# A change to a kernel

A Trainium2 kernel in raw Bass. Each change is traced through the code before it is run; then its result is given, and at the end why.

## The inputs

From the reference program:

~~~python
kernel_name = 'mk_flamingo_gated_d2_seqx_r8_9a86ac'
~~~

The reference program's inputs, by name, type and shape:

~~~text
x: float32 [4, 256, 256]
ctx_512: float32 [4, 256, 64]
g_xattn: float32 [2]
g_ffn: float32 [2]
L0_xattn_W0: float32 [8, 64, 32]
L0_xattn_a_self0: float32 [8, 32]
L0_xattn_a_neigh0: float32 [8, 32]
L0_xattn_b0: float32 [8, 32]
L0_xattn_W1: float32 [8, 256, 32]
L0_xattn_a_self1: float32 [8, 32]
L0_xattn_a_neigh1: float32 [8, 32]
L0_xattn_b1: float32 [8, 32]
L0_ffn_gate_w: float32 [704, 256]
L0_ffn_up_w: float32 [704, 256]
L0_ffn_down_w: float32 [256, 704]
L0_ffn_gate_s: float32 [704]
L0_ffn_up_s: float32 [704]
L0_ffn_down_s: float32 [256]
L1_xattn_Wq: float32 [64, 64]
L1_xattn_Wk: float32 [64, 64]
L1_xattn_gamma_raw: float32 []
L1_ffn_gate_w: float32 [8, 256]
L1_ffn_w1: float32 [8, 512, 256]
L1_ffn_w2: float32 [8, 256, 512]
L1_ffn_w3: float32 [8, 512, 256]
~~~

## The kernel

This version passes the check below. Parts that the changes do not touch are left out, as marked.

~~~python
from contextlib import ExitStack
import concourse.bass as bass
from concourse import mybir
F32, I32, U32 = mybir.dt.float32, mybir.dt.int32, mybir.dt.uint32
ALU = mybir.AluOpType
ACT = mybir.ActivationFunctionType
AX = mybir.AxisListType
P = 128
B, N, C = 4, 256, 256
T = B * N // P
D = 64
H, FO = 8, 32
WX = H * FO + 2 * H
INTER = 704
IT = -(-INTER // P)
E, F = 8, 512
# ... lines 17 to 23 left out
HT = T // 2
HN = HT * P
EPS = 1e-5
BIG = 1e10
LEAD, ULPS, LOGIT = 2e4, 2.0 ** -21, 2000.0
def rows(ap):
# ... lines 30 to 32 left out
    flat = ap if len(ap.shape) == 1 else ap.rearrange("a b -> (a b)")
    return flat.rearrange("(a n) -> a n", a=1).to_broadcast([P, n])
def build(nc, x_in, ctx_in, ctxT_in, g_xattn, g_ffn, gamma, w0_in, w0T_in, b0_in, w1_in, w1T_in, a_in, b1_in,
          gw_in, uw_in, dw_in, gs_in, us_in, ds_in, wq_in, wk_in, rg_in, e1_in, e3_in, e2_in,
          out, force_general=False):
    xn3_dram = nc.dram_tensor("xn3_rows", [B * N, C], F32, kind="Internal").ap()
    ctx = ExitStack()
    with ctx:
        def sb(name, shape, dt=F32):
            return ctx.enter_context(nc.sbuf_tensor(name, shape, dt))
        def sem(name):
            return ctx.enter_context(nc.semaphore(name))
        PS = ctx.enter_context(nc.psum_tensor("PS", [P, 8, 512], F32))
        ident = sb("ident", [P, P])
        ones = sb("ones", [P, P])
        before = sb("before", [P, P])
# ... lines 49 to 55 left out
        ctx_s = sb("ctx_s", [P, T, D])
        ctxT = sb("ctxT", [D, B * N])
        w0x = sb("w0x", [D, WX])
        w1x = sb("w1x", [P, 2, WX])
        b0 = sb("b0", [P, 2])
        b1 = sb("b1", [P, C])
        gates = sb("gates", [P, 5])
        tg = sb("tg", [P, 5])
        cc = sb("cc", [P, 4])
        e1 = sb("e1", [P, E * 1024])
        e3 = sb("e3", [P, E * 1024])
        e2 = sb("e2", [P, E * 1024])
        gw = e1[:, 5 * 1024:5 * 1024 + 2 * INTER].rearrange("p (k n) -> p k n", k=2)
        uw = e3[:, 5 * 1024:5 * 1024 + 2 * INTER].rearrange("p (k n) -> p k n", k=2)
        dw = e2[:, 5 * 1024:5 * 1024 + IT * C].rearrange("p (k n) -> p k n", k=IT)
        gs = sb("gs", [P, IT])
        us = sb("us", [P, IT])
        hgs = sb("hgs", [P, IT])
        cgu = sb("cgu", [P, IT])
        dsr = sb("dsr", [P, C])
        wq = sb("wq", [D, D])
# ... lines 77 to 90 stand in the diff
        xnT = sb("xnT", [P, 2, 2, HN])
        th = sb("th", [P, 2, F])
        wbuf = sb("wbuf", [P, 2, F])
        hT = sb("hT", [P, IT, HN])
# ... lines 95 to 100 stand in the diff
        a2 = sb("a2", [P, T, N])
        top8 = sb("top8", [P, 2, 8])
        rs = sb("rs", [P, 3, HT])
        stat = sb("stat", [P, HT, 6])
        mv = sb("mv", [P, HT, 2])
# ... lines 106 to 124 stand in the diff
        idxf = sb("idxf", [P, T, 2])
        O = sb("O", [P, 2, T, E])
        Os = sb("Os", [P, T, E])
# ... lines 128 to 179 left out
        sim_copied = sem("sim_copied")
# ... lines 181 to 190 left out
        hotT_done = sem("hotT_done")
        hotT_copied = sem("hotT_copied")
        g0_done = sem("g0_done")
        g0_copied = sem("g0_copied")
        h0_done = sem("h0_done")
        h0_exp = sem("h0_exp")
        h0_ready = sem("h0_ready")
        feat_done = sem("feat_done")
        feat_copied = sem("feat_copied")
        out1_done = sem("out1_done")
        out1_read = sem("out1_read")
        out1_exp = sem("out1_exp")
        good_ready = sem("good_ready")
        graph_over = sem("graph_over")
        bad_counted = sem("bad_counted")
        flag_ready = sem("flag_ready")
# ... lines 207 to 242 left out
        y_done = sem("y_done")
        y_scaled = sem("y_scaled")
# ... lines 245 to 261 stand in the diff
        BATCH_STEPS = PRE_STEPS + MID_STEPS + POST_STEPS + 2 * H * HEAD_STEPS
        block = ctx.enter_context(nc.Block())
        @block.sync
        def _(sp):
            xv = x_in.rearrange("(t p) c -> p t c", p=P)
            sp.dma_start(x[:, 0:HT, :], xv[:, 0:HT, :]).then_inc(x_loaded[0], 16)
            sp.dma_start(ctxT[:, :], ctxT_in).then_inc(qk_loaded, 16)
            sp.dma_start(ctx_s[:, :, :], ctx_in.rearrange("(t p) d -> p t d", p=P)).then_inc(ctx_loaded, 16)
            sp.dma_start(w0x[:, 0:H * FO], w0_in).then_inc(gat_loaded, 16)
            sp.dma_start(w1x[:, :, 0:H * FO], w1_in.rearrange("(k p) n -> p k n", p=P)).then_inc(gat_loaded, 16)
            sp.dma_start(b0[:, :], b0_in).then_inc(gat_loaded, 16)
            sp.dma_start(b1[:, :], rows(b1_in)).then_inc(gat_loaded, 16)
# ... lines 274 to 282 left out
            sp.dma_start(dsr[:, :], rows(ds_in)).then_inc(ffn_loaded, 16)
            sp.dma_start(rg[:, :, :], rg_in.rearrange("(k p) n -> p k n", p=P)).then_inc(router_loaded, 16)
# ... lines 285 to 294 stand in the diff
                    load_expert(5)
                    load_expert(6)
                sp.wait_ge(x3_ready, h + 1)
                sp.dma_start(out.rearrange("(t p) c -> p t c", p=P)[:, h * HT:(h + 1) * HT, :],
                             xr[:, h * HT:(h + 1) * HT, :]).then_inc(out_stored, 16)
# ... lines 300 to 305 left out
        def _(pool):
            done = [0]
            def own(ins):
                done[0] += 1
                ins.then_inc(pool_done, 1)
                pool.wait_ge(pool_done, done[0])
            pool.memset(ones[:, :], 1.0).then_inc(consts, 1)
# ... lines 313 to 326 left out
            pool.memset(zc[:, 0:2 * C], 0.0).then_inc(consts, 1)
# ... lines 328 to 331 left out
            def gather(j, q):
                pool.tensor_copy(gidx[q][:, :], idsu[:, bass.ds(j, 1)]).then_inc(gidx_set, 1)
# ... lines 334 to 339 left out
            def scatter(j, q):
                pool.tensor_copy(sidx[q][:, :], idsu[:, bass.ds(j, 1)]).then_inc(sidx_set, 1)
# ... lines 342 to 344 left out
                pool.indirect_dma_start(
                    out=out, out_offset=bass.IndirectOffsetOnAxis(ap=sidx[q][:, 0:1], axis=0),
                    in_=yv[q], in_offset=None,
                    bounds_check=bound, oob_is_err=False, compute_op=ALU.add).then_inc(scattered[q], 16)
# ... lines 349 to 378 left out
        def _(act):
            copy = ACT.Copy
# ... lines 381 to 385 left out
            act.dma_start(avec, a_in.rearrange("l (k p) n -> p l k n", p=P)).then_inc(logits_loaded, 16)
            act.dma_start(w0T, w0T_in.rearrange("(k p) n -> p k n", p=P)).then_inc(logits_loaded, 16)
            act.dma_start(w1T, w1T_in.rearrange("(k p) n -> p k n", p=P)).then_inc(logits_loaded, 16)
            act.wait_ge(gates_loaded, 48)
            act.activation(tg[:, 0:4], gates[:, 0:4], ACT.Tanh)
            act.activation(tg[:, 4:5], gates[:, 4:5], ACT.Tanh, scale=0.5).then_inc(gates_tanh, 1)
            def sims(h):
                for q in range(2):
                    act.wait_ge(qk_done, q + 1)
                    act.activation(qk[0:D, q * 512:(q + 1) * 512].rearrange("p (a n) -> p a n", a=1),
                                   PS[0:D, q:q + 1, :], copy).then_inc(qk_copied, 1)
                for q in range(2):
                    act.wait_ge(qk_done, q + 3)
                    act.activation(zb[0:D, q * 512:(q + 1) * 512], PS[0:D, 2 + q, :], copy).then_inc(qk_copied, 1)
                for q in range(4):
                    act.wait_ge(sim_done, q + 1)
                    act.activation(sim[:, 2 * q:2 * q + 2, :], PS[:, q, :].rearrange("p (a n) -> p a n", a=2),
                                   copy, scale=1.0 / 16.0).then_inc(sim_copied, 1)
# ... lines 404 to 414 stand in the diff
                act.activation(a2[:, :, :], sim[:, :, :], ACT.Tanh, scale=0.5).then_inc(act_done, 1)
                act.wait_ge(act_done, 1)
                act.activation(a2[:, :, :], a2[:, :, :], copy, bias=1.0).then_inc(sig_ready, 1)
# ... lines 418 to 447 stand in the diff
                    start = b * BATCH_STEPS + 1
                    for at in (PRE_STEPS, PRE_STEPS + H * HEAD_STEPS + MID_STEPS):
                        with act.Fori(0, H) as hd:
                            act.wait_ge(sem_g, start + hd * HEAD_STEPS + (at + 6))
                            act.activation(gEa[:, 0, :], gEb[:, 0, :], ACT.Exp, bias=gnm[:, 0:1],
                                           accum_out=gsum[:, 0:1])
                            act.activation(gEa[:, 1, :], gEb[:, 1, :], ACT.Exp, bias=gnm[:, 1:2],
                                           accum_out=gsum[:, 1:2]).then_inc(sem_g, 1)
                        act.wait_ge(sem_g, start + (at + H * HEAD_STEPS + 2))
                        act.activation(gEb[:, :, :], gEa[:, :, :], ACT.Exp).then_inc(sem_g, 1)
                act.wait_ge(sem_g, 1 + 2 * BATCH_STEPS)
            def graph_check(h):
                act.wait_ge(flag_ready, h + 1)
# ... lines 461 to 463 left out
            def transposed(n):
                act.wait_ge(xnT_done, n + 1)
                if n >= 2:
                    act.wait_ge(ffn_u_done, IT * (n - 1))
                act.activation(xnT[:, n % 2, :, :], PS[:, 6:8, :], copy).then_inc(xnT_copied, 1)
            def ffn_norm(h):
                transposed(XT["ffn", h])
            def ffn_up(h, it):
# ... lines 472 to 478 left out
                act.activation(th[0:M, n % 2, :], PS[0:M, n % 2, :], ACT.Tanh,
                               scale=hgs[0:M, it:it + 1]).then_inc(ffn_tanh, 1)
            def router(h):
                transposed(XT["moe", h])
            steps = dict(sims=sims, logits=logits, sigmoids=sigmoids, graph_hot=graph_hot, graph_first=graph_first,
                         graph_hidden=graph_hidden, graph_feat=graph_feat, graph_out=graph_out,
                         graph_check=graph_check, ffn_norm=ffn_norm, ffn_up=ffn_up, router=router)
# ... lines 486 to 492 left out
            def copy_xgT(j, q):
                act.wait_ge(xgT_done, j + 1)
                act.activation(xgT[q], PS[:, 4, q * 256:(q + 1) * 256].rearrange("p (k n) -> p k n", k=2),
                               copy).then_inc(xgT_copied, 1)
# ... lines 497 to 499 left out
            def copy_hhT(j, q):
                act.wait_ge(hhT_done, j + 1)
                act.activation(hhT[q], PS[:, 5, :], copy).then_inc(hhT_copied, 1)
            def scale_y(j, q):
                act.wait_ge(y_done, j + 1)
                act.activation(yv[q], PS[:, 6 + q, 0:C], copy,
                               scale=coef[:, bass.ds(j, 1)]).then_inc(y_scaled, 1)
# ... lines 507 to 529 left out
        def _(dve):
            done = [0]
            def own(ins):
                done[0] += 1
                ins.then_inc(dve_done, 1)
                dve.wait_ge(dve_done, done[0])
# ... lines 536 to 541 left out
            def stats(src, n):
                for i in range(HT):
                    ins = dve.bn_stats(stat[:, i, :], src[:, i, :])
                own(ins)
                for i in range(HT):
# ... lines 547 to 555 stand in the diff
                k = (TOPK - 1) % 8
                for t in range(0, T, 2):
                    removed = [None, None]
                    for r in range(ROUNDS):
# ... lines 560 to 565 left out
                        for q in range(2):
# ... lines 567 to 571 left out
                            else:
                                dve.scalar_tensor_tensor(out=a2[:, t + q, :], in0=sim[:, t + q, :],
                                                         scalar=top8[:, q, k:k + 1], in1=a2[:, t + q, :],
                                                         op0=ALU.is_ge, op1=ALU.mult).then_inc(a2_ready, 1)
# ... lines 576 to 578 left out
            def search(n):
                for _ in range(n):
                    if rounds_done[0] < ROUNDS * T // 2:
                        if rounds_done[0] == 0:
                            dve.wait_ge(sig_ready, 1)
                        if rounds_done[0] and rounds_done[0] % ROUNDS == 0:
                            dve.wait_ge(a2_ready, 2 * (rounds_done[0] // ROUNDS))
                        next(searching)
                        rounds_done[0] += 1
            def graph_hot(h):
                if h == 0:
                    dve.wait_ge(consts, CONSTS)
# ... lines 591 to 614 stand in the diff
                dve.wait_ge(gates_tanh, 1)
                own(dve.tensor_scalar(cc[:, 0:1], tg[:, 4:5], 0.5, 0.5, ALU.mult, ALU.add))
                own(dve.tensor_scalar(cc[:, 1:2], cc[:, 0:1], -1.0, 1.0, ALU.mult, ALU.add))
                own(dve.tensor_tensor(cc[:, 2:3], cc[:, 1:2], tg[:, 1:2], ALU.mult))
                own(dve.tensor_scalar(cc[:, 3:4], cc[:, 0:1], tg[:, 1:2], 0.25, ALU.mult, ALU.mult))
                dve.wait_ge(ffn_loaded, 16 * 7)
                own(dve.tensor_scalar(hgs[:, :], gs[:, :], 0.5, None, ALU.mult))
                own(dve.tensor_tensor(cgu[:, :], hgs[:, :], us[:, :], ALU.mult))
# ... lines 623 to 634 stand in the diff
                dve.wait_ge(st0_copied, 1)
                n = HT * 2 * H
                own(dve.scalar_tensor_tensor(out=gsm[:, 0:n].rearrange("p (t n) -> p t n", t=HT),
# ... lines 638 to 656 stand in the diff
                g = general[h]
                dve.memset(gnm[:, :], 0.0).then_inc(g, 1)
                def step(at, ins):
                    ins.then_inc(g, 1)
                def heads(start, at, b):
                    with dve.Fori(0, H) as hd:
                        k = start + hd * HEAD_STEPS + at
# ... lines 664 to 669 left out
                        for m in range(2):
                            ins = dve.tensor_scalar(gEa[:, m, :], PS[:, 6, 0:N],
                                                    gfeat[:, m, bass.ds(hd + H * FO, 1)], None, ALU.add)
                        ins.then_inc(g, 1)
                        dve.wait_ge(g, k + 3)
                        dve.scalar_tensor_tensor(out=gEb[:, :, :], in0=gEa[:, :, :], scalar=0.2, in1=gEa[:, :, :],
                                                 op0=ALU.mult, op1=ALU.max).then_inc(g, 1)
# ... lines 677 to 683 stand in the diff
                        dve.wait_ge(g, k + 7)
                        dve.reciprocal(grs[:, :], gsum[:, :]).then_inc(g, 1)
                        dve.wait_ge(g, k + 9)
                        dve.tensor_copy(gEb[:, :, :], PS[:, 7, :].rearrange("p (a b) -> p a b", a=2)).then_inc(g, 1)
                        dve.wait_ge(g, k + 11)
                        for m in range(2):
                            ins = dve.tensor_scalar(gout[:, m, bass.ds(hd * FO, FO)],
                                                    PS[:, 6, m * FO:(m + 1) * FO], grs[:, m:m + 1], None, ALU.mult)
                        ins.then_inc(g, 1)
                with dve.Fori(0, 2) as b:
                    start = b * BATCH_STEPS + 1
                    dve.wait_ge(g, start)
                    dve.tensor_copy(gctxT[:, :], ctxT[:, bass.ds(b * N + h * HN, N)]).then_inc(g, 1)
                    dve.wait_ge(g, start + 2)
                    dve.tensor_copy(gfeat[:, :, :], PS[:, 6:8, 0:WX]).then_inc(g, 1)
# ... lines 699 to 706 left out
                    dve.tensor_scalar(gEa[:, :, :], gEb[:, :, :], -1.0, None, ALU.add).then_inc(g, 1)
# ... lines 708 to 714 left out
                    dve.tensor_copy(gfeat[:, :, :], PS[:, 6:8, 0:WX]).then_inc(g, 1)
                    heads(start, PRE_STEPS + H * HEAD_STEPS + MID_STEPS, b)
                    k = start + (PRE_STEPS + 2 * H * HEAD_STEPS + MID_STEPS)
                    dve.wait_ge(g, k)
                    dve.tensor_tensor(gout[:, :, :], gout[:, :, :], b1[:, :].unsqueeze(1).to_broadcast([P, 2, C]),
                                      ALU.add).then_inc(g, 1)
                    dve.wait_ge(g, k + 1)
                    dve.tensor_scalar(gEa[:, :, :], gout[:, :, :], 0.0, None, ALU.min).then_inc(g, 1)
# ... lines 723 to 734 stand in the diff
                    general_path(h)
                add_graph(h)
            def normalise(h, n):
                stats(half(xr, h), n)
                for i in range(HT):
                    ins = dve.tensor_scalar(xn[:, i, :], xr[:, h * HT + i, :], mv[:, i, 0:1], rstd[:, i:i + 1],
                                            ALU.subtract, ALU.mult)
                return ins
            def ffn_norm(h):
                if h == 1:
                    dve.wait_ge(xnT_done, 1)
                normalise(h, LN["ffn", h]).then_inc(xn_ready, 1)
            def ffn_up(h, it):
# ... lines 748 to 750 left out
                own(dve.scalar_tensor_tensor(out=wbuf[0:M, n % 2, :], in0=th[0:M, n % 2, :], scalar=1.0,
                                             in1=PS[0:M, n % 2, :], op0=ALU.add, op1=ALU.mult))
                dve.wait_ge(ffn_u_done, n + 1)
                if h == 1:
                    dve.wait_ge(down_done, 1)
                dve.scalar_tensor_tensor(out=hT[0:M, it, :], in0=wbuf[0:M, n % 2, :], scalar=cgu[0:M, it:it + 1],
                                         in1=PS[0:M, 2 + n % 2, :], op0=ALU.mult, op1=ALU.mult)\
# ... lines 758 to 769 stand in the diff
                stats(half(xr, h), LN["attn", h])
                own(dve.tensor_scalar(rs[:, 0, :], rstd[:, :], cc[:, 2:3], None, ALU.mult))
                own(dve.scalar_tensor_tensor(out=rs[:, 1, :], in0=mv[:, :, 0], scalar=-1.0, in1=rs[:, 0, :],
                                             op0=ALU.mult, op1=ALU.mult))
                own(dve.tensor_scalar(rs[:, 2, :], rs[:, 0, :], 1.0, None, ALU.add))
                for i in range(HT):
                    ins = dve.tensor_scalar(xr[:, h * HT + i, :], xr[:, h * HT + i, :], rs[:, 2, i:i + 1],
# ... lines 777 to 779 left out
                xh = half(xr, h).rearrange("p t c -> p (t c)")
# ... lines 781 to 784 left out
            def router(h):
# ... lines 786 to 790 left out
                normalise(h, LN["moe", h]).then_inc(xn_ready, 1)
                dve.wait_ge(scores_done, h + 1)
                dve.tensor_copy(half(sc, h), PS[:, 6, 0:HT * E].rearrange("p (t e) -> p t e", t=HT))\
                   .then_inc(scores_read, 1)
                dve.wait_ge(scores_read, h + 1)
                for t in range(h * HT, (h + 1) * HT):
                    ins = dve.max(out=mx8[:, t, :], in_=sc[:, t, :])
                own(ins)
# ... lines 799 to 805 stand in the diff
            for stage in SCHEDULE:
                name, *at = stage
                if name in steps:
                    steps[name](*at)
                search(FILL.get(stage, 0))
# ... lines 811 to 815 left out
            dve.tensor_tensor(Os[:, :, :], O[:, 0], O[:, 1], ALU.add).then_inc(onehots_ready, 1)
# ... lines 817 to 847 left out
            dve.tensor_scalar(eoff[:, :], eblk[:, :], float(E - 1), 1024.0, ALU.min, ALU.mult).then_inc(eoff_ready, 1)
# ... lines 849 to 873 left out
            dve.tensor_tensor(idsu[:, :], PS[:, 6, NL:2 * NL], lst[:, :], ALU.add).then_inc(list_ready, 1)
            def gate(j, me):
                dve.wait_ge(silu_tanh, j + 1)
                dve.scalar_tensor_tensor(out=wbuf[:, me, :], in0=th[:, me, :], scalar=1.0, in1=PS[:, me, :],
                                         op0=ALU.add, op1=ALU.mult).then_inc(w_ready, 1)
                dve.wait_ge(w_ready, j + 1)
                dve.wait_ge(up3_done, j + 1)
                dve.tensor_tensor(hh[me], wbuf[:, me, :], PS[:, 2 + me, :], ALU.mult).then_inc(gated, 1)
# ... lines 882 to 892 left out
        def _(pe):
            def sims(h):
# ... lines 895 to 900 left out
                for t in range(T):
                    b = t // 2
                    mm = pe.matmul(PS[:, t // 2, (t % 2) * N:(t % 2 + 1) * N], qk[0:D, t * P:(t + 1) * P],
                                   zb[0:D, b * N:(b + 1) * N], start=True, stop=True)
                    if t % 2:
# ... lines 906 to 921 stand in the diff
                for b in range(2):
# ... lines 923 to 943 stand in the diff
                for i in range(HT):
# ... lines 945 to 951 stand in the diff
                pe.wait_ge(feat_copied, HT * (h + 1))
# ... lines 953 to 961 stand in the diff
                g = general[h]
                def heads(start, at):
                    with pe.Fori(0, H) as hd:
                        k = start + hd * HEAD_STEPS + at
                        pe.wait_ge(g, k + 1)
                        for m in range(2):
                            mm = pe.matmul(PS[:, 6, m * P:(m + 1) * P], ones[:, :], gD[:, m, :], start=True, stop=True)
# ... lines 969 to 981 left out
                with pe.Fori(0, 2) as b:
# ... lines 983 to 997 left out
                    for m in range(2):
                        for kk in range(2):
                            mm = pe.matmul(PS[:, 6 + m, 0:WX], gout[:, kk, m * P:(m + 1) * P], w1x[:, kk, :],
                                           start=(kk == 0), stop=(kk == 1))
                    mm.then_inc(g, 1)
                    heads(start, PRE_STEPS + H * HEAD_STEPS + MID_STEPS)
# ... lines 1004 to 1010 stand in the diff
                    general_path(h)
            def turn_tokens(n):
                pe.wait_ge(xn_ready, n + 1)
                for i in range(HT):
                    for k in range(2):
                        mm = pe.transpose(PS[:, 6 + k, i * P:(i + 1) * P], xn[:, i, k * P:(k + 1) * P], ident[:, :])
                mm.then_inc(xnT_done, 1)
            def ffn_norm(h):
                turn_tokens(XT["ffn", h])
                pe.wait_ge(xnT_copied, XT["ffn", h] + 1)
                if h == 0:
                    pe.wait_ge(ffn_loaded, 16 * 7)
                    pe.wait_ge(sim_copied, 4)
            def ffn_up(h, it):
# ... lines 1025 to 1033 left out
            def ffn_down(h):
                pe.wait_ge(ffn_h_ready, IT * (h + 1))
# ... lines 1036 to 1044 left out
            def attn(h):
# ... lines 1046 to 1058 left out
            def router(h):
# ... lines 1060 to 1067 left out
            steps = dict(sims=sims, logits=logits, graph_hot=graph_hot, graph_first=graph_first,
                         graph_hidden=graph_hidden, graph_feat=graph_feat, graph_out=graph_out,
                         graph_check=graph_check, ffn_norm=ffn_norm, ffn_up=ffn_up, ffn_down=ffn_down, attn=attn,
                         router=router)
# ... lines 1072 to 1092 left out
            pe.matmul(PS[:, 7, 0:1], ones[:, :], one8[:, 0:1], start=True, stop=True).then_inc(list_done, 1)
# ... lines 1094 to 1123 left out
            at = expert(0)
# ... lines 1125 to 1128 left out
            def pair(i, first=False):
                for q in range(2):
                    j = i * 2 + (1 + q)
                    me, other = (q + 1) % 2, q
                    at = expert(j)
# ... lines 1134 to 1197 left out
~~~

## The check

Each version is built for the chip and then run in the instruction-level simulator with its race detector on. The run must end, and the outputs must be finite and agree with the reference within bounds. A version can fail by a data race, a semaphore race, a deadlock, NaN or inf, wrong values, a read of memory that it has not written, or a refusal by the build. The simulator fills memory that was never written with NaN and refuses most reads of bytes that still belong to an earlier tile.

## Change 1, to the kernel above

~~~diff
--- before.py
+++ after.py
@@ -77,14 +77,14 @@
         wk = sb("wk", [D, D])
         rg = sb("rg", [P, 2, E])
         xr = x
-        mask = e1[:, 7 * 1024:8 * 1024].rearrange("p (t c) -> p t c", t=HT)
-        hot = e3[:, 7 * 1024:8 * 1024].rearrange("p (t c) -> p t c", t=HT)
-        hotT = e2[:, 7 * 1024:8 * 1024].rearrange("p (b m c) -> p b m c", b=2, m=2)
-        g0T = sb("g0T", [D, HN])
-        h0T = sb("h0T", [P, 2, HN])
-        feat = sb("feat", [P, HT, WX])
+        at = (7 * 1024, 3 * 1024)
+        mask = [e1[:, a:a + 1024].rearrange("p (t c) -> p t c", t=HT) for a in at]
+        hot = [e3[:, a:a + 1024].rearrange("p (t c) -> p t c", t=HT) for a in at]
+        hotT = [e2[:, a:a + 1024].rearrange("p (b m c) -> p b m c", b=2, m=2) for a in at]
+        g0T = [sb("g0T", [D, HN]), e3[0:D, 4 * 1024:4 * 1024 + HN]]
+        h0T = [sb("h0T", [P, 2, HN]), e2[:, 4 * 1024:5 * 1024].rearrange("p (k n) -> p k n", k=2)]
+        feat = [sb("feat", [P, HT, WX]), sb("feat1", [P, HT, WX])]
         st0 = sb("st0", [P, T, 2 * H])
-        za = sb("za", [P, HT * C])
         zb = sb("zb", [P, HT * C])
         zc = sb("zc", [P, HT * C])
         xn = sb("xn", [P, HT, C])
@@ -95,6 +95,7 @@
         w0T = wbuf[:, 0, 0:2 * D].rearrange("p (k n) -> p k n", k=2)
         avec = wbuf[:, 0, 2 * D:2 * D + 4 * 2 * H].rearrange("p (l k n) -> p l k n", l=2, k=2)
         w1T = wbuf[:, 1, :].rearrange("p (k n) -> p k n", k=2)
+        z = [zb, zc]
         qk = zc
         sim = sb("sim", [P, T, N])
         work = sb("work", [P, 2, N])
@@ -106,19 +107,20 @@
         veps = sb("veps", [P, HT])
         rstd = sb("rstd", [P, HT])
         top = sb("top", [P, HT, 8])
-        good = sb("good", [P, HT + 2 * HT * 2 * H])
+        lead = sb("lead", [P, 2, HT])
+        good = sb("good", [P, 2, HT + 2 * HT * 2 * H])
         gsm = sb("gsm", [P, 2 * HT * 2 * H])
-        gmin = sb("gmin", [P, 2])
+        gmin = sb("gmin", [P, 2, 2])
         flag = sb("flag", [P, 2], I32)
         gctxT = sb("gctxT", [D, N])
-        gfeat = feat[:, 0:2, :]
+        gfeat = feat[0][:, 0:2, :]
         gD = sb("gD", [P, 2, P])
-        gEa = h0T[:, 0, :].rearrange("p (a n) -> p a n", a=2)
-        gEb = h0T[:, 1, :].rearrange("p (a n) -> p a n", a=2)
+        gEa = h0T[0][:, 0, :].rearrange("p (a n) -> p a n", a=2)
+        gEb = h0T[0][:, 1, :].rearrange("p (a n) -> p a n", a=2)
         gnm = sb("gnm", [P, 2])
         gsum = sb("gsum", [P, 2])
         grs = sb("grs", [P, 2])
-        gout = feat[:, 2:4, 0:C]
+        gout = feat[0][:, 2:4, 0:C]
         sc = sb("sc", [P, T, E])
         mx8 = sb("mx8", [P, T, 8])
         ix8 = sb("ix8", [P, T, 8], U32)
@@ -245,17 +247,17 @@
         sidx_set = sem("sidx_set")
         scattered = [sem(f"scattered{q}") for q in range(2)]
         CONSTS = 11
-        LN = {("graph", 0): 0, ("ffn", 0): 1, ("graph", 1): 2, ("ffn", 1): 3,
+        BANK = (6, 4)
+        LN = {("graph", 0): 0, ("graph", 1): 1, ("ffn", 0): 2, ("ffn", 1): 3,
               ("attn", 0): 4, ("moe", 0): 5, ("attn", 1): 6, ("moe", 1): 7}
         XT = {("ffn", 0): 0, ("ffn", 1): 1, ("moe", 0): 2, ("moe", 1): 3}
-        SCHEDULE = ([("sims", 0), ("logits", 0), ("graph_hot", 0), ("graph_first", 0), ("graph_hidden", 0),
-                     ("graph_feat", 0), ("sigmoids", 0),
-                     ("graph_out", 0), ("graph_check", 0), ("ffn_norm", 0)]
-                    + [s for it, g in enumerate(["graph_hot", "graph_first", "graph_hidden", "graph_feat",
-                                                 "graph_out", "graph_check"])
-                       for s in [("ffn_up", 0, it), (g, 1)]]
-                    + [("ffn_down", 0), ("ffn_norm", 1), ("ffn_up", 1, 0), ("ffn_up", 1, 1),
-                       ("attn", 0), ("ffn_up", 1, 2), ("ffn_up", 1, 3), ("router", 0),
+        SCHEDULE = ([("sims", 0), ("graph_hot", 0), ("graph_first", 0), ("logits", 0), ("graph_hot", 1),
+                     ("graph_hidden", 0), ("graph_first", 1), ("graph_feat", 0), ("graph_hidden", 1),
+                     ("graph_out", 0), ("graph_feat", 1), ("sigmoids", 0), ("graph_check", 0), ("graph_out", 1),
+                     ("ffn_norm", 0), ("graph_check", 1)]
+                    + [("ffn_up", 0, it) for it in range(2)] + [("ffn_norm", 1)]
+                    + [("ffn_up", 0, it) for it in range(2, IT)] + [("ffn_down", 0), ("ffn_up", 1, 0),
+                       ("ffn_up", 1, 1), ("ffn_up", 1, 2), ("attn", 0), ("ffn_up", 1, 3), ("router", 0),
                        ("ffn_up", 1, 4), ("ffn_up", 1, 5), ("ffn_down", 1), ("attn", 1), ("router", 1)])
         HEAD_STEPS = 12
         PRE_STEPS, MID_STEPS, POST_STEPS = 3, 7, 5
@@ -285,10 +287,11 @@
             def load_expert(e):
                 for w, src in ((e1, e1_in), (e3, e3_in), (e2, e2_in)):
                     sp.dma_start(w[:, e * 1024:(e + 1) * 1024], src[e]).then_inc(experts_loaded, 16)
-            for e in range(5):
+            for e in range(3):
                 load_expert(e)
             sp.wait_ge(graph_over, 2)
-            load_expert(7)
+            for e in (3, 4, 7):
+                load_expert(e)
             for h in range(2):
                 if h == 1:
                     sp.wait_ge(down_done, 2)
@@ -404,11 +407,11 @@
             def logits(h):
                 act.wait_ge(gat_loaded, 16 * 4)
                 act.wait_ge(wa_done, 1)
-                act.activation(w0x[:, H * FO:WX], PS[0:D, 5, 0:2 * H], copy)
-                act.activation(w1x[:, :, H * FO:WX], PS[:, 5, 2 * H:6 * H].rearrange("p (k n) -> p k n", k=2),
+                act.activation(w0x[:, H * FO:WX], PS[0:D, 0, 0:2 * H], copy)
+                act.activation(w1x[:, :, H * FO:WX], PS[:, 0, 2 * H:6 * H].rearrange("p (k n) -> p k n", k=2),
                                copy).then_inc(wa_copied, 1)
                 act.wait_ge(st0_done, 1)
-                act.activation(st0[:, :, :], PS[:, 4, 0:T * 2 * H].rearrange("p (t n) -> p t n", t=T),
+                act.activation(st0[:, :, :], PS[:, 1, 0:T * 2 * H].rearrange("p (t n) -> p t n", t=T),
                                copy).then_inc(st0_copied, 1)
             def sigmoids(h):
                 act.wait_ge(sim_copied, 4)
@@ -418,30 +421,23 @@
             def graph_hot(h):
                 for b in range(2):
                     act.wait_ge(hotT_done, 2 * h + b + 1)
-                    if h == 1:
-                        act.wait_ge(out1_done, 1)
-                    act.activation(hotT[:, b, :, :], PS[:, 6 + b, :].rearrange("p (m n) -> p m n", m=2),
+                    act.activation(hotT[h][:, b, :, :], PS[:, BANK[h] + b, :].rearrange("p (m n) -> p m n", m=2),
                                    copy).then_inc(hotT_copied, 1)
             def graph_first(h):
                 act.wait_ge(g0_done, h + 1)
-                if h == 1:
-                    act.wait_ge(h0_done, 1)
-                act.activation(g0T[:, :], PS[0:D, 6, :], copy).then_inc(g0_copied, 1)
+                act.activation(g0T[h][:, :], PS[0:D, BANK[h], :], copy).then_inc(g0_copied, 1)
             def graph_hidden(h):
                 act.wait_ge(h0_done, h + 1)
                 for k in range(2):
-                    ins = act.activation(zb[:, k * HN:(k + 1) * HN], PS[:, 6 + k, :], ACT.Exp, bias=b0[:, k:k + 1])
+                    ins = act.activation(z[h][:, k * HN:(k + 1) * HN], PS[:, BANK[h] + k, :], ACT.Exp, bias=b0[:, k:k + 1])
                 ins.then_inc(h0_exp, 1)
             def graph_feat(h):
                 for i in range(HT):
                     act.wait_ge(feat_done, HT * h + i + 1)
-                    if h == 1:
-                        act.wait_ge(out1_done, 1)
-                        act.wait_ge(good_ready, 1)
-                    act.activation(feat[:, i, :], PS[:, 6 + i % 2, 0:WX], copy).then_inc(feat_copied, 1)
+                    act.activation(feat[h][:, i, :], PS[:, BANK[h] + i % 2, 0:WX], copy).then_inc(feat_copied, 1)
             def graph_out(h):
                 act.wait_ge(out1_done, h + 1)
-                act.activation(zb[:, :], PS[:, 6:8, :].rearrange("p b n -> p (b n)"), ACT.Exp).then_inc(out1_exp, 1)
+                act.activation(z[h][:, :], PS[:, BANK[h]:BANK[h] + 2, :].rearrange("p b n -> p (b n)"), ACT.Exp).then_inc(out1_exp, 1)
             def general_path(h):
                 sem_g = general[h]
                 with act.Fori(0, 2) as b:
@@ -547,9 +543,9 @@
                     ins = dve.bn_aggr(mv[:, i, :], stat[:, i, :])
                 own(ins)
                 dve.tensor_scalar(veps[:, :], mv[:, :, 1], EPS, None, ALU.add).then_inc(var_ready, 1)
-                if n:
-                    search(1)
+                search(FILL.get(("deviation", n), 0))
                 dve.wait_ge(rstd_ready, n + 1)
+            FILL = {}
             def half(t, h):
                 return t[:, h * HT:(h + 1) * HT, :]
             def thresholds():
@@ -591,24 +587,22 @@
                 dve.wait_ge(x_loaded[h], 16)
                 stats(half(x, h), LN["graph", h])
                 for i in range(HT):
-                    ins = dve.tensor_scalar(za[:, i * C:(i + 1) * C], x[:, h * HT + i, :], mv[:, i, 0:1],
+                    ins = dve.tensor_scalar(mask[h][:, i, :], x[:, h * HT + i, :], mv[:, i, 0:1],
                                             rstd[:, i:i + 1], ALU.subtract, ALU.mult)
                 own(ins)
-                own(dve.tensor_scalar(mask[:, :, :].rearrange("p a b -> p (a b)"), za[:, :], 1.0, BIG,
-                                      ALU.subtract, ALU.mult))
-                for i in range(HT):
-                    ins = dve.max(out=top[:, i, :], in_=mask[:, i, :])
+                flat = mask[h].rearrange("p a b -> p (a b)")
+                own(dve.tensor_scalar(flat, flat, 1.0, BIG, ALU.subtract, ALU.mult))
+                for i in range(HT):
+                    ins = dve.max(out=top[:, i, :], in_=mask[h][:, i, :])
                 own(ins)
-                if h == 1:
-                    dve.wait_ge(hotT_done, 2)
-                for i in range(HT):
-                    ins = dve.tensor_scalar(hot[:, i, :], mask[:, i, :], top[:, i, 0:1], None, ALU.is_ge)
+                for i in range(HT):
+                    ins = dve.tensor_scalar(hot[h][:, i, :], mask[h][:, i, :], top[:, i, 0:1], None, ALU.is_ge)
                     ins.then_inc(hot_ready, 1)
-                own(dve.scalar_tensor_tensor(out=good[:, 4:8], in0=top[:, :, 0], scalar=-1.0,
+                own(dve.scalar_tensor_tensor(out=lead[:, 0, :], in0=top[:, :, 0], scalar=-1.0,
                                              in1=top[:, :, 0], op0=ALU.mult, op1=ALU.max))
-                own(dve.tensor_scalar(good[:, 8:12], good[:, 4:8], ULPS, LEAD, ALU.mult, ALU.add))
-                own(dve.tensor_tensor(good[:, 4:8], top[:, :, 0], top[:, :, 1], ALU.subtract))
-                own(dve.tensor_tensor(good[:, 0:4], good[:, 4:8], good[:, 8:12], ALU.is_gt))
+                dve.tensor_tensor(lead[:, 1, :], top[:, :, 0], top[:, :, 1], ALU.subtract)
+                own(dve.tensor_scalar(lead[:, 0, :], lead[:, 0, :], ULPS, LEAD, ALU.mult, ALU.add))
+                own(dve.tensor_tensor(good[:, h, 0:HT], lead[:, 1, :], lead[:, 0, :], ALU.is_gt))
                 if h == 0:
                     setup()
             def setup():
@@ -623,12 +617,10 @@
                 dve.tensor_scalar(dsr[:, :], dsr[:, :], tg[:, 2:3], None, ALU.mult).then_inc(scales_ready, 1)
             def graph_hidden(h):
                 dve.wait_ge(h0_exp, h + 1)
-                own(dve.tensor_scalar(za[:, :], zb[:, :], 1.0, 1.0, ALU.min, ALU.subtract))
-                if h == 1:
-                    dve.wait_ge(feat_done, HT)
+                own(dve.tensor_scalar(z[h][:, :], z[h][:, :], 1.0, 1.0, ALU.min, ALU.subtract))
                 for k in range(2):
-                    ins = dve.scalar_tensor_tensor(out=h0T[:, k, :], in0=PS[:, 6 + k, :], scalar=b0[:, k:k + 1],
-                                                   in1=za[:, k * HN:(k + 1) * HN], op0=ALU.add, op1=ALU.max)
+                    ins = dve.scalar_tensor_tensor(out=h0T[h][:, k, :], in0=PS[:, BANK[h] + k, :],
+                                                   scalar=b0[:, k:k + 1], in1=z[h][:, k * HN:(k + 1) * HN], op0=ALU.add, op1=ALU.max)
                 ins.then_inc(h0_ready, 1)
             def graph_feat(h):
                 dve.wait_ge(feat_copied, HT * (h + 1))
@@ -638,19 +630,20 @@
                                              in0=half(st0, h), scalar=-1.0, in1=half(st0, h),
                                              op0=ALU.mult, op1=ALU.max))
                 own(dve.scalar_tensor_tensor(out=gsm[:, n:2 * n].rearrange("p (t n) -> p t n", t=HT),
-                                             in0=feat[:, :, H * FO:WX], scalar=-1.0, in1=feat[:, :, H * FO:WX],
+                                             in0=feat[h][:, :, H * FO:WX], scalar=-1.0, in1=feat[h][:, :, H * FO:WX],
                                              op0=ALU.mult, op1=ALU.max))
-                own(dve.tensor_scalar(good[:, HT:HT + 2 * n], gsm[:, :], LOGIT, None, ALU.is_le))
-                own(dve.tensor_reduce(gmin[:, 0:1], good[:, :], AX.X, ALU.min))
-                dve.tensor_scalar(gmin[:, 1:2], gmin[:, 0:1], -1.0, 1.0 if not force_general else 2.0,
+                own(dve.tensor_scalar(good[:, h, HT:HT + 2 * n], gsm[:, :], LOGIT, None, ALU.is_le))
+                own(dve.tensor_reduce(gmin[:, h, 0:1], good[:, h, :], AX.X, ALU.min))
+                dve.tensor_scalar(gmin[:, h, 1:2], gmin[:, h, 0:1], -1.0, 1.0 if not force_general else 2.0,
                                   ALU.mult, ALU.add).then_inc(good_ready, 1)
             def graph_out(h):
                 dve.wait_ge(out1_exp, h + 1)
-                own(dve.tensor_scalar(za[:, :], zb[:, :], 1.0, 1.0, ALU.min, ALU.subtract))
-                own(dve.tensor_tensor(za[:, :], PS[:, 6:8, :].rearrange("p b n -> p (b n)"), za[:, :], ALU.max))
+                own(dve.tensor_scalar(z[h][:, :], z[h][:, :], 1.0, 1.0, ALU.min, ALU.subtract))
+                own(dve.tensor_tensor(z[h][:, :], PS[:, BANK[h]:BANK[h] + 2, :].rearrange("p b n -> p (b n)"),
+                                      z[h][:, :], ALU.max))
             def add_graph(h):
                 xh = half(xr, h).rearrange("p t c -> p (t c)")
-                dve.scalar_tensor_tensor(out=xh, in0=za[:, :], scalar=tg[:, 0:1], in1=xh,
+                dve.scalar_tensor_tensor(out=xh, in0=z[h][:, :], scalar=tg[:, 0:1], in1=xh,
                                          op0=ALU.mult, op1=ALU.add).then_inc(graph_over, 1)
                 dve.wait_ge(graph_over, h + 1)
             def general_path(h):
@@ -677,7 +670,7 @@
                         dve.wait_ge(g, k + 4)
                         dve.tensor_tensor(gEb[:, :, :].rearrange("p a b -> p (a b)"),
                                           gEb[:, :, :].rearrange("p a b -> p (a b)"),
-                                          mask[:, :, :].rearrange("p a b -> p (a b)")[:, bass.ds(b * (2 * N), 2 * N)],
+                                          mask[h].rearrange("p a b -> p (a b)")[:, bass.ds(b * (2 * N), 2 * N)],
                                           ALU.add).then_inc(g, 1)
                         dve.wait_ge(g, k + 5)
                         dve.tensor_reduce(gnm[:, :], gEb[:, :, :], AX.X, ALU.max, negate=True).then_inc(g, 1)
@@ -723,12 +716,12 @@
                     dve.wait_ge(g, k + 3)
                     dve.tensor_scalar(gEa[:, :, :], gEb[:, :, :], -1.0, None, ALU.add).then_inc(g, 1)
                     dve.wait_ge(g, k + 4)
-                    dve.tensor_tensor(za[:, bass.ds(b * (2 * C), 2 * C)].rearrange("p (a c) -> p a c", a=2),
+                    dve.tensor_tensor(z[h][:, bass.ds(b * (2 * C), 2 * C)].rearrange("p (a c) -> p a c", a=2),
                                       gEa[:, :, :], gout[:, :, :], ALU.max).then_inc(g, 1)
                 dve.wait_ge(g, 1 + 2 * BATCH_STEPS)
             def graph_check(h):
                 dve.wait_ge(bad_counted, h + 1)
-                dve.tensor_scalar(flag[:, h:h + 1], PS[:, 5, 0:1], 1.0, None, ALU.min).then_inc(flag_ready, 1)
+                dve.tensor_scalar(flag[:, h:h + 1], PS[:, 3, 0:1], 1.0, None, ALU.min).then_inc(flag_ready, 1)
                 dve.wait_ge(flag_ready, h + 1)
                 r = dve.value_load(flag[0:1, h:h + 1], min_val=0, max_val=1)
                 with dve.If(r):
@@ -758,12 +751,12 @@
                    .then_inc(ffn_h_ready, 1)
             def ffn_down(h):
                 dve.wait_ge(down_done, h + 1)
-                dve.tensor_tensor(za[:, :].rearrange("p (t c) -> p t c", t=HT),
+                dve.tensor_tensor(z[h][:, :].rearrange("p (t c) -> p t c", t=HT),
                                   PS[:, 4:6, :].rearrange("p b (t c) -> p (b t) c", t=2),
                                   dsr[:, :].unsqueeze(1).to_broadcast([P, HT, C]), ALU.mult).then_inc(down_read, 1)
                 dve.wait_ge(down_read, h + 1)
                 own(dve.tensor_tensor(half(xr, h).rearrange("p t c -> p (t c)"),
-                                      half(xr, h).rearrange("p t c -> p (t c)"), za[:, :], ALU.add))
+                                      half(xr, h).rearrange("p t c -> p (t c)"), z[h][:, :], ALU.add))
             def attn(h):
                 while rounds_done[0] < ROUNDS * HT // 2 * (h + 1):
                     search(1)
@@ -799,7 +792,6 @@
                 for t in range(h * HT, (h + 1) * HT):
                     ins = dve.max_index(out=ix8[:, t, :], in_max=mx8[:, t, :], in_values=sc[:, t, :])
                 own(ins)
-            FILL = {}
             steps = dict(graph_hot=graph_hot, graph_hidden=graph_hidden,
                          graph_feat=graph_feat, graph_out=graph_out, graph_check=graph_check,
                          ffn_norm=ffn_norm, ffn_up=ffn_up, ffn_down=ffn_down, attn=attn, router=router)
@@ -906,16 +898,17 @@
                         mm.then_inc(sim_done, 1)
             def logits(h):
                 pe.wait_ge(logits_loaded, 48)
+                pe.wait_ge(sim_copied, 2)
                 for k in range(2):
-                    pe.matmul(PS[0:D, 5, 0:2 * H], w0T[:, k, :], avec[:, 0, k, :], start=(k == 0), stop=(k == 1))
+                    pe.matmul(PS[0:D, 0, 0:2 * H], w0T[:, k, :], avec[:, 0, k, :], start=(k == 0), stop=(k == 1))
                 for f in range(2):
                     for k in range(2):
-                        mm = pe.matmul(PS[:, 5, (f + 1) * 2 * H:(f + 2) * 2 * H], w1T[:, k, f * P:(f + 1) * P],
+                        mm = pe.matmul(PS[:, 0, (f + 1) * 2 * H:(f + 2) * 2 * H], w1T[:, k, f * P:(f + 1) * P],
                                        avec[:, 1, k, :], start=(k == 0), stop=(k == 1))
                 mm.then_inc(wa_done, 1)
                 pe.wait_ge(wa_copied, 1)
                 for t in range(T):
-                    mm = pe.matmul(PS[:, 4, t * 2 * H:(t + 1) * 2 * H], ctxT[:, t * P:(t + 1) * P],
+                    mm = pe.matmul(PS[:, 1, t * 2 * H:(t + 1) * 2 * H], ctxT[:, t * P:(t + 1) * P],
                                    w0x[:, H * FO:WX], start=True, stop=True)
                 mm.then_inc(st0_done, 1)
             def graph_hot(h):
@@ -923,21 +916,21 @@
                     pe.wait_ge(hot_ready, HT * h + 2 * b + 2)
                     for m in range(2):
                         for n in range(2):
-                            mm = pe.transpose(PS[:, 6 + b, m * 256 + n * P:m * 256 + (n + 1) * P],
-                                              hot[:, 2 * b + n, m * P:(m + 1) * P], ident[:, :])
+                            mm = pe.transpose(PS[:, BANK[h] + b, m * 256 + n * P:m * 256 + (n + 1) * P],
+                                              hot[h][:, 2 * b + n, m * P:(m + 1) * P], ident[:, :])
                     mm.then_inc(hotT_done, 1)
             def graph_first(h):
                 pe.wait_ge(ctx_loaded, 16)
                 pe.wait_ge(hotT_copied, 2 * h + 2)
                 for b in range(2):
                     for m in range(2):
-                        mm = pe.matmul(PS[0:D, 6, b * 256:(b + 1) * 256], ctx_s[:, h * HT + 2 * b + m, :],
-                                       hotT[:, b, m, :], start=(m == 0), stop=(m == 1))
+                        mm = pe.matmul(PS[0:D, BANK[h], b * 256:(b + 1) * 256], ctx_s[:, h * HT + 2 * b + m, :],
+                                       hotT[h][:, b, m, :], start=(m == 0), stop=(m == 1))
                 mm.then_inc(g0_done, 1)
             def graph_hidden(h):
                 pe.wait_ge(g0_copied, h + 1)
                 for k in range(2):
-                    mm = pe.matmul(PS[:, 6 + k, :], w0x[:, k * P:(k + 1) * P], g0T[:, :], start=True, stop=True)
+                    mm = pe.matmul(PS[:, BANK[h] + k, :], w0x[:, k * P:(k + 1) * P], g0T[h][:, :], start=True, stop=True)
                 mm.then_inc(h0_done, 1)
             def graph_feat(h):
                 pe.wait_ge(h0_ready, h + 1)
@@ -945,7 +938,7 @@
                     if i >= 2:
                         pe.wait_ge(feat_copied, HT * h + i - 1)
                     for k in range(2):
-                        mm = pe.matmul(PS[:, 6 + i % 2, 0:WX], h0T[:, k, i * P:(i + 1) * P], w1x[:, k, :],
+                        mm = pe.matmul(PS[:, BANK[h] + i % 2, 0:WX], h0T[h][:, k, i * P:(i + 1) * P], w1x[:, k, :],
                                        start=(k == 0), stop=(k == 1))
                     mm.then_inc(feat_done, 1)
             def graph_out(h):
@@ -953,9 +946,10 @@
                 for i in range(HT):
                     b, n = i // 2, i % 2
                     for m in range(2):
-                        mm = pe.matmul(PS[:, 6 + b, n * 256:(n + 1) * 256], hotT[:, b, m, n * P:(n + 1) * P],
-                                       feat[:, 2 * b + m, 0:H * FO], start=(m == 0), stop=False)
-                    mm = pe.matmul(PS[:, 6 + b, n * 256:(n + 1) * 256], ones[0:1, :], b1[0:1, :],
+                        mm = pe.matmul(PS[:, BANK[h] + b, n * 256:(n + 1) * 256],
+                                       hotT[h][:, b, m, n * P:(n + 1) * P],
+                                       feat[h][:, 2 * b + m, 0:H * FO], start=(m == 0), stop=False)
+                    mm = pe.matmul(PS[:, BANK[h] + b, n * 256:(n + 1) * 256], ones[0:1, :], b1[0:1, :],
                                    start=False, stop=True)
                 mm.then_inc(out1_done, 1)
             def general_path(h):
@@ -1004,7 +998,8 @@
                 pe.wait_ge(g, 1 + 2 * BATCH_STEPS)
             def graph_check(h):
                 pe.wait_ge(good_ready, h + 1)
-                pe.matmul(PS[:, 5, 0:1], ones[:, :], gmin[:, 1:2], start=True, stop=True).then_inc(bad_counted, 1)
+                pe.wait_ge(sim_copied, 4)
+                pe.matmul(PS[:, 3, 0:1], ones[:, :], gmin[:, h, 1:2], start=True, stop=True).then_inc(bad_counted, 1)
                 pe.wait_ge(flag_ready, h + 1)
                 r = pe.value_load(flag[0:1, h:h + 1], min_val=0, max_val=1)
                 with pe.If(r):
~~~

### Trace

1. Hunks in order.
- Allocations: `mask`, `hot`, `hotT` become pairs at columns 7168 and 3072 of `e1`/`e3`/`e2`. `g0T[1]` lies in `e3` at 4096, `h0T[1]` in `e2` at 4096, `feat1` is new, and `za` goes.
- `z = [zb, zc]`. `lead` is new, `good` and `gmin` gain a half index, and the general path's views use index 0.
- `BANK = (6, 4)`, the LN numbers and SCHEDULE change.
- Expert loads: 0..2 early; 3, 4, 7 after `graph_over` 2.
- ACT: logits read banks 0 and 1. The graph steps use `BANK[h]`, and three waits are removed.
- DVE: `search(1)` leaves `stats`, and `FILL` moves. `graph_hot` works in `mask`, and `za` becomes `z[h]`. The flag is read from bank 3.
- PE: logits write banks 0 and 1 behind `sim_copied` 2. `graph_check` writes bank 3 behind `sim_copied` 4.

2. Do the new views collide with live weights? `gw` spans 5120..6527, and `dw` spans 5120..6655. The half 1 views span 3072..5119, so they are disjoint from both. Experts 0..2 end at column 3071. Experts 3 and 4 wait on `sp.wait_ge(graph_over, 2)`. Before that increment DVE has waited `out1_exp` 2, which follows `out1_done` 2 and therefore PE's last reads of `hotT[1]`, `h0T[1]` and `hot[1]`. ACT's write and PE's read of `g0T[1]` come earlier on the same chain. The load order stays 0,1,2,3,4,7,5,6, so cumulative counts of `experts_loaded` keep their meaning.

3. Space: `za` returns 4096 bytes. `feat1` costs 4*272*4 = 4352, `lead` 32, `good` 132*4 = 528 and `gmin` 8. Growth is about 824 bytes. The full total cannot be formed because allocations are left out. The visible ones come to roughly 200,000 bytes, against about 212,992 usable.

4. Is LN order the order in which DVE calls `stats`? DVE runs graph 0, graph 1, ffn 0, ffn 1, attn 0, moe 0, attn 1, moe 1, which are numbers 0..7. `dve.wait_ge(rstd_ready, n + 1)` therefore rises by one each time. The producer of `rstd` is left out. `mv` and `rstd` are rewritten only after `own(ins)` closed the first half's reads.

5. Deadlock by schedule. PE: sims, hot0, first0, logits, hot1, hidden0, first1, feat0, hidden1, out0, feat1, check0, out1, norm0, check1. ACT and DVE walk the same list. PE logits need `sim_copied` 2, given in ACT `sims`, the first stage. DVE hot1 follows `setup()`, which needs `gates_tanh` (before ACT `sims`) and `ffn_loaded` 112 from loads. No stage waits on a later one.

6. Half 0 banks. hot0 writes 6 and 7. first0 waits `hotT_copied` 2, so both are read. hidden0 waits `g0_copied` 1. feat0 waits `h0_ready` 1, which follows ACT's exp and DVE's reads. Trip i=2 waits `feat_copied` 1, and i=3 waits 2. out0 waits 4. The transposes of ffn_norm 0 wait `xn_ready` 1, issued after DVE's `own` read of banks 6:8. This chain is complete.

7. Half 1 banks 4 and 5. hot1 waits `hot_ready` 6 and 8. first1 waits `hotT_copied` 4. hidden1 waits `g0_copied` 2, and feat1 waits `h0_ready` 2. Then i=2 waits `feat_copied` 5, and out1 waits 8. ACT completes feat0 before feat1, so each count is unambiguous. The next writer, ffn_down 0, waits `ffn_h_ready` 6, which DVE reaches after graph_out 1. Logits no longer use banks 4 and 5.

8. Could logits hit sim data or the FFN? Banks 0 and 1 are free at `sim_copied` 2. The second group writes bank 1 after `wa_copied`. Later, ffn_up 0,1 writes bank 1. ACT's read ends at `st0_copied`, which DVE awaits before `good_ready`, and PE awaits that in graph_check. The logits groups in bank 0 are issued one after another on disjoint columns. By the Trainium skill's PSUM page, a group's `first_mm` clears bits and leaves finished data alone.

9. Bank 3 for the flag: `pe.wait_ge(sim_copied, 4)` frees it. The second matmul follows PE's `flag_ready` 1 wait, after DVE's read. ffn_up on bank 3 comes after `flag_ready` 2. The operand `gmin[:, h, 1:2]` is one fp32 column per partition, which is legal.

10. First reads with graph_first 0 ahead of logits: it reads only `ctx_s` (after `ctx_loaded` 16) and `hotT[0]`. hidden0 reads `w0x` after PE waited `wa_copied` 1, behind ACT's `gat_loaded` 64, so `b0`, `b1` and `w1x` are covered too.

11. Does `z` clash with `qk`? ACT writes `zc[0:64]` and `zb[0:64]` in sims, and PE reads both. ACT hidden0 and hidden1 overwrite them only after `h0_done`, later on PE. Pool also runs `pool.memset(zc[:, 0:2 * C], 0.0).then_inc(consts, 1)`. DVE waits `consts` for CONSTS before hot0, and hidden1 depends on that. Within half h: ACT exp, DVE in-place clamp with `own`, `h0_ready`, PE feat, ACT feat, PE out, ACT exp again. No live value is lost. `add_graph(0)` reads `zb`, which ACT does not write again in the printed stages. ffn_down h reuses `z[h]` after its add. Later aliases of `zb` and `zc` are left out; the routed gather follows `list_ready`.

12. Removed ACT waits `out1_done` 1 and `good_ready` 1 protected the single `hotT` and `feat`; each half now has its own. `h0_done` 1 protected `g0T`, also split. DVE's `hotT_done` 2 and `feat_done` HT protected `hot` and `h0T`, likewise split.

13. New DVE code: `dve.tensor_tensor(lead[:, 1, :], ...)` has no increment, and its reader runs two instructions later. The `own` on the intervening `tensor_scalar` makes DVE wait for a later completion on a strict FIFO engine. The Vector page also says one intervening DVE op removes the stale read. Its write is disjoint from `lead[:, 0, :]`. The in-place `tensor_scalar(flat, flat, ...)` has exactly equal operands, not a shifted overlap. `good[:, h, :]` has 4+128 entries, all written before the reduction.

14. Search: `FILL` is bound before any call of `stats`, and all rounds fall to attn. attn 0 loops until 2*ROUNDS rounds and attn 1 until 4*ROUNDS. `sig_ready` comes from ACT sigmoids, long before. PE attn's waits are left out, but its place in the schedule matches DVE's.

15. ffn_norm 1 between ffn_up 0,1 and 0,2: `xn` is rewritten after `xnT_done` 1. Banks 6 and 7 are free since PE waited `xnT_copied` 1. ACT writes `xnT[:, 1]`, while ffn_up 0 would read slot 0. router 0 rewrites slot 0 after `ffn_u_done` 6. `hT` stays guarded by `down_done` 1.

16. If the general path is taken for h=1, it uses banks 6 and 7, `feat[0]` and `h0T[0]`. PE has waited `xnT_copied` 1, and half 0's uses ended with `graph_over` 1. `mask[1]` stays intact until `graph_over` 2, and the result goes to `z[1]`.

17. Weighing: no fault was met. The riskiest new access is half 1's scratch inside expert slots 3 and 4, closed by `sp.wait_ge(graph_over, 2)` before those loads. Left-out uses of `zb`, `zc` and the old names remain the residual doubt. The forecast is a pass.

Verdict before the run: it passes the check (chance of passing: 84 in 100).

### Result

The version passed the check.

## Why change 1 passed

A near version deadlocked:

~~~text
DeadlockException: Deadlock detected!
simulate(): machine quiescent with 59 timeline(s) still parked — deadlock:
  core 0 I-129: parked on SemWait { wait: SyncWait { sync_type: semaphore, id: 116, ant_name: Some("var_ready"), wait_mode: sem_ge_imm, wait_value: Some(3), wait_reg: None }, receive_overhead_ns: 35 }
  core 0 I-2008: parked on SemWait { wait: SyncWait { sync_type: semaphore, id: 131, ant_name: Some("hot_ready"), wait_mode: sem_ge_imm, wait_value: Some(6), wait_reg: None }, receive_overhead_ns: 29 }
[cut]
~~~

From that version to this one (the hunks that bear on the fault; 4 others are left out):

~~~diff
--- before.py
+++ after.py
@@ -543,7 +544,7 @@
                 own(ins)
                 dve.tensor_scalar(veps[:, :], mv[:, :, 1], EPS, None, ALU.add).then_inc(var_ready, 1)
-                if n:
-                    search(1)
+                search(FILL.get(("deviation", n), 0))
                 dve.wait_ge(rstd_ready, n + 1)
+            FILL = {}
             def half(t, h):
                 return t[:, h * HT:(h + 1) * HT, :]
@@ -792,5 +793,4 @@
                     ins = dve.max_index(out=ix8[:, t, :], in_max=mx8[:, t, :], in_values=sc[:, t, :])
                 own(ins)
-            FILL = {}
             steps = dict(graph_hot=graph_hot, graph_hidden=graph_hidden,
                          graph_feat=graph_feat, graph_out=graph_out, graph_check=graph_check,
~~~

The easiest place to break is DVE's `stats` for `("graph", 1)`, now `n` = 1 and placed ahead of `("sigmoids", 0)`. The line that keeps it right is `search(FILL.get(("deviation", n), 0))`: with `FILL = {}` it emits nothing.

The near version still had `if n:` and `search(1)`. At `rounds_done[0] == 0` that emits `dve.wait_ge(sig_ready, 1)`. ACT gives `sig_ready` only in `sigmoids`, which it reaches after `graph_hot(1)`, where it waits `hotT_done` 3. PE gives that increment only after `hot_ready` 6, and DVE gives `hot_ready` 6 only after leaving `stats`. The cycle is DVE, ACT, PE, DVE.

The message fits. I-2008 is parked on `hot_ready` 6, the wait of PE's `graph_hot(1)`. I-129, on `var_ready` 3, is likely the left-out producer of `rstd`: two increments came, so DVE passed the one just before `search(1)`. DVE's own entry is cut.

In the kernel before the change, `("ffn", 0)` had number 1 and stood after `("sigmoids", 0)`, so the same search was harmless. The rule, that a wait must not precede on its queue what its increment depends on, comes from the code.

The split of `good` and `gmin` by half guards values that the interleaved halves would otherwise overwrite (not run).

On a chip. No chip run of this version is shown, and a pass in the simulator leaves that open.

The trace in hindsight. The forecast was right. Step 14 comes nearest to deciding it: all search rounds fall to `attn`, after ACT's `sigmoids`. Step 5 finds no stage waiting on a later one, but neither step says that a search left in `stats` 1 would close a cycle through `sig_ready`. Step 17 ranks the expert slots as the riskiest access instead.

One count is wrong. Step 1 says that three ACT waits are removed, but the diff removes four `act.wait_ge` lines under three `if h == 1:` guards: `out1_done` 1 in `graph_hot` and again in `graph_feat`, `h0_done` 1, and `good_ready` 1. Step 12 accounts for what they protected, so the forecast does not change. Recounted: growth is 4352 + 32 + 528 + 8 - 4096 = 824 bytes, and `attn` loops to 2 and then 4 times ROUNDS.

Steps 3, 4, 11 and 14 touch left-out lines: other allocations, the producer of `rstd`, later uses of `zb` and `zc`, and PE's `attn`. The pass settles these for the simulated run.

To carry over. When a schedule is reordered and stage numbers are reassigned, expand helper calls that depend on the number (here `if n: search(1)`) at their new place, and check that the other engines can reach each increment waited for without needing anything this engine issues after the wait.
